# A change to a kernel

A Trainium2 kernel in raw Bass. Each change is traced through the code before it is run; then its result is given, and at the end why.

## The inputs

From the reference program:

~~~python
kernel_name = 'mk_adaln_d1_jaxref_r8_5c7f53'
~~~

The reference program's inputs, by name, type and shape:

~~~text
L0_attn_x: float32 [2, 1024, 128]
L0_attn_q_w: float32 [128, 128]
L0_attn_q_b: float32 [128]
L0_attn_k_w: float32 [128, 128]
L0_attn_k_b: float32 [128]
L0_attn_v_w: float32 [128, 128]
L0_attn_v_b: float32 [128]
L0_attn_o_w: float32 [128, 128]
L0_attn_o_b: float32 [128]
L0_ffn_gate_w: float32 [128, 8]
L0_ffn_w1: float32 [8, 128, 256]
L0_ffn_b1: float32 [8, 256]
L0_ffn_w2: float32 [8, 256, 128]
L0_ffn_b2: float32 [8, 128]
L0_ffn_ln_g: float32 [8, 128]
L0_ffn_ln_b: float32 [8, 128]
L0_c: float32 [2, 128]
L0_wmod: float32 [128, 768]
~~~

## The kernel

This version passes the check below. Parts that the changes do not touch are left out, as marked.

~~~python
import numpy as np
import concourse.bass as bass
from concourse import mybir
from contextlib import ExitStack
BATCH, SEQ, D = 2, 1024, 128
HEADS, DH, WINDOW = 16, 8, 32
EXPERTS, FF = 8, 256
P = 128
STEP = 256
TILES = STEP // P
STEPS = BATCH * SEQ // STEP
PER_BATCH = SEQ // STEP
BLK = WINDOW
KEYS = 2 * BLK
NBLK = STEP // BLK
GROUPS, HG = 4, 4
GC = HG * DH
QUARTERS = GROUPS
PAIRS = NBLK // 2
UNITS = NBLK
ROW = BLK + SEQ
CH = FF // P
HALF = EXPERTS // 2
VP = DH + 1
LN1_EPS, LN2_EPS, FFN_EPS = 1e-5, 1e-5, 1e-6
def build(nc, t, out):
    fp32, f32r = mybir.dt.float32, mybir.dt.float32r
    bf16, fp16, u32 = mybir.dt.bfloat16, mybir.dt.float16, mybir.dt.uint32
    ALU = mybir.AluOpType
    ACT = mybir.ActivationFunctionType
    AX = mybir.AxisListType.X
    ctx = ExitStack()
    with ctx:
        def sb(name, shape, dt=fp32):
            return ctx.enter_context(nc.sbuf_tensor(name, shape, dt))
        def sem(name):
            return ctx.enter_context(nc.semaphore(name))
        X = sb("x_tokens", [P, STEPS * TILES, D])
        PACKS = {"mod": ((("cT", (BATCH,)), ("w_mod", (6, D))), P),
# ... lines 40 to 56 left out
        cT, w_mod, ident, b_qk, w_qk = part["cT"], part["w_mod"], part["ident"], part["b_qk"], part["w_qk"]
        w_v, headmask, b_v, w_o = part["w_v"], part["headmask"], part["b_v"], part["w_o"]
        rep, maskf = part["rep"], part["masks"]
        center, iota, w_gate, b1 = part["center"], part["iota"], part["w_gate"], part["b1"]
# ... lines 61 to 90 left out
        ln_bG = sb("ln_bG", [P, BATCH, D])
# ... lines 92 to 113 left out
        h2_lo = sb("h2_lo", [P, 2, STEP], f32r)
        gsc = sb("gsc", [P, TILES, EXPERTS])
        gtop = sb("gtop", [P, TILES, 8])
        gidx = sb("gidx", [P, TILES, 8], u32)
        gidf = sb("gidf", [P, TILES, 2])
        gdif = sb("gdif", [P, TILES])
        gexp = sb("gexp", [P, TILES])
        gden = sb("gden", [P, TILES])
        gw = sb("gw", [P, TILES, 2])
        wsel = sb("wsel", [P, TILES, 2, EXPERTS])
        wexp = sb("wexp", [P, TILES, EXPERTS])
        wexpT = sb("wexpT", [P, STEP])
        hid = sb("hid", [P, EXPERTS, CH, STEP])
        zsq = sb("zsq", [P, 2, HALF * D])
        zss = sb("zss", [P, 2, HALF])
        zvar = sb("zvar", [P, 2, HALF])
# ... lines 130 to 133 left out
        def bank(name, shape=(P, 512), dt=fp32):
            return ctx.enter_context(nc.psum_tensor(name, list(shape), dt))
        S = [bank("score0"), bank("score1"), bank("score2"), bank("score3")]
        U = [bank("turns0"), bank("turns1")]
        zB = [bank("z0"), bank("z1")]
# ... lines 139 to 151 left out
        q_proj, q_ready, v_proj, v_ready = sem("q_proj"), sem("q_ready"), sem("v_proj"), sem("v_ready")
        scored, shifted, exped = sem("scored"), sem("shifted"), sem("exped")
        p_turned, p_out, pv_done = sem("p_turned"), sem("p_out"), sem("pv_done")
        attn_ready, o_done, x1_s = sem("attn_ready"), sem("o_done"), sem("x1_s")
        stats2, rstd2_s, xn2_s, x2T_s = sem("stats2"), sem("rstd2_s"), sem("xn2_s"), sem("x2T_s")
        h2_s, h2T_s = sem("h2_s"), sem("h2T_s")
        gate_done, g_out, gdif_s, gexp_s, wexp_s = sem("gate_done"), sem("g_out"), sem("gdif_s"), sem("gexp_s"), sem("wexp_s")
        wT_done, wT_out, lnb_done, lnb_out = sem("wT_done"), sem("wT_out"), sem("lnb_done"), sem("lnb_out")
        up_done, gelu_s, z_done, sq_s = sem("up_done"), sem("gelu_s"), sem("z_done"), sem("sq_s")
        ss_s, coef_s, u_done, y_s = sem("ss_s"), sem("coef_s"), sem("u_done"), sem("y_s")
        stored, b_o_s, xb_s = sem("stored"), sem("b_o_s"), sem("xb_s")
        bias_o, bias_o_s = sem("bias_o"), sem("bias_o_s")
        ss_act = sem("ss_act")
        y_last = sem("y_last")
        w2_mean_s = sem("w2_mean_s")
        mask_s, set_idle = sem("mask_s"), sem("set_idle")
        block = ctx.enter_context(nc.Block())
        def bc(ap, dim, n):
            return ap.unsqueeze(dim).to_broadcast([*ap.shape[:dim], n, *ap.shape[dim:]])
        def z_bank(f, q):
            return S[q] if f == STEPS - 1 and q > 1 else zB[q % 2]
        def here(n):
            return n // PER_BATCH, n % PER_BATCH * STEP
        def by_key(ap):
            return ap.rearrange("p (u k) -> p u k", k=KEYS)
        def steps(front, body):
            front(0)
            for i in range(STEPS + 1):
                body(i, i < STEPS, i > 0, i + 1 < STEPS)
        class Chain:
            def __init__(self, eng, s):
                self.eng, self.s, self.n = eng, s, 0
            def link(self, ins):
                self.n += 1
                ins.then_inc(self.s, 1)
                self.eng.wait_ge(self.s, self.n)
        F_LOADS = [(b2, "b2"), (ln_b, "ln_b")]
        ALL_F = 16 * (len(F_LOADS) + 1)
        x_view = t["x"].rearrange("b (n p) d -> p (b n) d", p=P)
        out_view = out.rearrange("b (n p) d -> p (b n) d", p=P)
        def whole(a):
            return a[tuple(slice(None) for _ in a.shape)]
        @block.sync
        def _(sp):
            def load_pack(name, signal):
                sp.dma_start(packs[name][:, :], t["pack_" + name]).then_inc(signal, 16)
# ... lines 198 to 243 left out
            def rstd_front(n):
                pool.wait_ge(stats1, n + 1)
                cn.link(g.tensor_scalar(var1[:, :], mv1[:, :, 1], LN1_EPS, None, ALU.add))
                g.tensor_tensor(rstd1[:, :], var1[:, :], mhalf[:, 0:TILES], ALU.pow).then_inc(rstd1_s, 1)
            def add_b_o(n):
                pool.wait_ge(xn1_s, n + 1)
                if n == 0:
                    pool.wait_ge(b_o_s, 1)
                xs = X[:, TILES * n:TILES * (n + 1), :]
                g.tensor_tensor(xs, xs, bc(b_oG[:, n // PER_BATCH, :], 1, TILES), ALU.add).then_inc(xb_s, 1)
# ... lines 254 to 269 left out
            def add_experts(f, q):
                half, tt = q // 2, q % 2
                at = half * HALF
                pool.wait_ge(u_done, 4 * f + q + 1)
                for n in (2, 1):
                    cf.link(g.tensor_tensor(ypart[:, tt, at:at + n, :], ypart[:, tt, at:at + n, :],
                                            ypart[:, tt, at + n:at + 2 * n, :], ALU.add))
                if half == 1:
                    cf.link(g.tensor_tensor(ypart[:, tt, 0, :], ypart[:, tt, 0, :], ypart[:, tt, at, :], ALU.add))
                    pool.wait_ge(lnb_out, f + 1)
                    if tt == 0:
                        if f > 0:
                            pool.wait_ge(stored, 16 * f)
                    last = g.tensor_tensor(yout[:, tt, :], ypart[:, tt, 0, :], X[:, TILES * f + tt, :], ALU.add)
                    if tt == 1:
                        last.then_inc(y_s, 1)
                    elif f == STEPS - 1:
                        last.then_inc(y_last, 1)
            def rstd_second(i):
                pool.wait_ge(stats2, i + 1)
                ca.link(g.tensor_scalar(var2[:, :], mv2[:, :, 1], LN2_EPS, None, ALU.add))
                g.tensor_tensor(rstd2[:, :], var2[:, :], mhalf[:, 0:TILES], ALU.pow).then_inc(rstd2_s, 1)
            def low_w1(h):
                if h == 0:
                    pool.wait_ge(w1_hi_s, 1)
                ee = slice(h * HALF // 2, (h + 1) * HALF // 2)
                g.tensor_tensor(w1_lo[:, ee, :, :], w1[:, ee, :, :], w1_hi[:, ee, :, :].bitcast(fp32),
                                ALU.subtract).then_inc(w1_lo_s, 1)
            def set_w2():
                pool.wait_ge(w2_mean_s, 1)
                for q in range(4):
                    rows = slice(q * EXPERTS * CH // 4, (q + 1) * EXPERTS * CH // 4)
                    g.tensor_tensor(w2[:, rows, :], w2[:, rows, :], bc(w2_mean[:, rows], 2, D),
                                    ALU.subtract).then_inc(w2_s, 1)
            def gated_ln(b):
                if b == 0:
                    pool.wait_ge(gates_s, 1)
                    pool.wait_ge(loaded_f, ALL_F)
                g.tensor_tensor(ln_gG[:, b, :, :], ln_g[:, :, :], bc(gates[:, b, 1, :], 1, EXPERTS), ALU.mult)
                g.tensor_tensor(ln_bG[0:EXPERTS, b, :], ln_b[:, :], gates[0:EXPERTS, b, 1, :], ALU.mult).then_inc(lng_s, 1)
            def front(n):
                rstd_front(n)
                rstd_front(n + 1)
                for h in range(4):
                    low_w1(h)
                set_w2()
            def body(i, att, ffn, nxt):
                n, f = i + 1, i - 1
                if nxt and i > 0:
                    rstd_front(n)
                if ffn:
                    coefficients(f, 0)
                if ffn:
                    coefficients(f, 1)
                if i == 0:
                    add_b_o(0)
                if nxt:
                    add_b_o(n)
                if ffn and att:
                    add_experts(f, 1)
                    add_experts(f, 0)
                if att:
                    rstd_second(i)
                if ffn:
                    coefficients(f, 2)
                if i == 0:
                    pool.wait_ge(h2_s, 1)
                    gated_ln(0)
                    gated_ln(1)
                if ffn:
                    coefficients(f, 3)
                if ffn and att:
                    add_experts(f, 2)
                    add_experts(f, 3)
                if i == STEPS:
                    add_experts(f, 0)
                    add_experts(f, 2)
            steps(front, body)
        @block.scalar
        def _(act):
# ... lines 350 to 353 left out
            def take_hT(n):
                act.wait_ge(xT_s, n + 1)
                b, at = here(n)
                a.activation(hT[:, b, at + BLK:at + BLK + STEP], U[0][:, 0:STEP], ACT.Identity, bias=modT[:, 0, b:b + 1],
                             scale=modT[:, 1, b:b + 1]).then_inc(hT_s, 1)
            def take_k(n):
                act.wait_ge(k_proj, n + 1)
                b, at = here(n)
                a.activation(kT[:, b, at + BLK:at + BLK + STEP], U[1][:, 0:STEP], ACT.Identity,
                             bias=b_qk[:, 1:2]).then_inc(k_ready, 1)
            def take_v(n):
                act.wait_ge(v_proj, n + 1)
                if n == 0:
                    act.wait_ge(set_pool, 4)
                if n > 1:
                    act.wait_ge(pv_done, 4 * n - 4)
                for half in range(2):
                    rows = slice(half * KEYS, (half + 1) * KEYS)
                    last = a.activation(v_bd[rows, n % 2, :, :, half, 0:DH].rearrange("p b h d -> p (b h) d"),
                                        U[1][rows, :].rearrange("p (m d) -> p m d", d=DH), ACT.Copy)
                last.then_inc(v_ready, 1)
            def exp(i, s):
                act.wait_ge(shifted, 4 * i + s + 1)
                if 4 * i + s - 3 > 0:
                    act.wait_ge(p_turned, 4 * i + s - 3)
                a.activation(prob[:, s, :], sdif[:, s, :], ACT.Exp, scale=float(DH) ** -0.5).then_inc(exped, 1)
            def take_probT(i, s):
                act.wait_ge(p_turned, 4 * i + s + 1)
                if 4 * i + s - 1 > 0:
                    act.wait_ge(pv_done, 4 * i + s - 1)
                a.activation(probT[:, s % 2, :], S[s][:, :], ACT.Copy).then_inc(p_out, 1)
            def square(f, q):
                act.wait_ge(z_done, 4 * f + q + 1)
                if f > 0:
                    act.wait_ge(ss_s, 2 * f)
                a.activation(zsq[:, q % 2, :], z_bank(f, q)[:, :], ACT.Square).then_inc(sq_s, 1)
            def exp_weight(f):
                act.wait_ge(gdif_s, f + 1)
                a.activation(gexp[:, :], gdif[:, :], ACT.Exp).then_inc(gexp_s, 1)
            def square_sum(f, q):
                act.wait_ge(z_done, 4 * f + q + 1)
                if 4 * f + q - 1 > 0:
                    act.wait_ge(coef_s, 4 * f + q - 1)
                for e in range(HALF):
                    last = a.activation(zsq[:, q % 2, e * D:(e + 1) * D], z_bank(f, q)[:, e * D:(e + 1) * D], ACT.Square,
                                        accum_out=zss[:, q % 2, e:e + 1])
                last.then_inc(ss_act, 1)
            def gelu_table():
                a.activation(table[:, :], one[:, :], ACT.Gelu)
            def gelu(i, e):
                act.wait_ge(up_done, 8 * i + e + 1)
                if e == 0:
                    if i > 0:
                        act.wait_ge(z_done, 4 * i)
                for c in range(CH):
                    last = a.activation(hid[:, e, c, :], U[(e + 1) % 2][:, c * STEP:(c + 1) * STEP], ACT.Gelu,
                                        bias=b1[:, e, c:c + 1])
                last.then_inc(gelu_s, 1)
            def front(n):
                act.wait_ge(set_att, 1)
                take_hT(n)
                take_k(n)
                take_v(n)
                act.wait_ge(loaded_ffn, 16)
                a.activation(ones_r[:, :], ones[:, :], ACT.Copy)
                a.activation(center_r[:, :], center[:, :], ACT.Copy)
                act.wait_ge(loaded_w1, 16)
                a.activation(w1_hi[:, :, :, :], w1[:, :, :, :], ACT.Copy).then_inc(w1_hi_s, 1)
            def body(i, att, ffn, nxt):
                n, f = i + 1, i - 1
                if i == STEPS:
                    exp_weight(f)
                    square_sum(f, 0)
                    square_sum(f, 1)
                    square_sum(f, 2)
                    square_sum(f, 3)
                if att:
                    exp(i, 0)
                if ffn and att:
                    exp_weight(f)
                if att:
                    exp(i, 1)
                    take_probT(i, 0)
                    exp(i, 2)
                if ffn and att:
                    square(f, 0)
                if att:
                    take_probT(i, 1)
                    exp(i, 3)
                    take_probT(i, 2)
                if nxt:
                    take_hT(n)
                if ffn and att:
                    square(f, 1)
                if att:
                    take_probT(i, 3)
                if nxt:
                    take_k(n)
                if nxt:
                    take_v(n)
                if ffn and att:
                    square_sum(f, 2)
                if att:
                    gelu_table()
                if ffn and att:
                    square_sum(f, 3)
                if att:
                    gelu(i, 0)
                    gelu(i, 1)
                    gelu(i, 2)
                    gelu(i, 3)
                    gelu(i, 4)
                    gelu(i, 5)
                    gelu(i, 6)
                    gelu(i, 7)
            steps(front, body)
        @block.vector
        def _(dve):
# ... lines 472 to 474 left out
            def split(hi, lo, src):
                pre.link(v.tensor_copy(hi, src))
                return v.tensor_tensor(lo, src, hi.bitcast(fp32), ALU.subtract)
            def norm_stats(chain, at, mv):
                for tt in range(TILES):
                    last = v.bn_stats(stats[:, tt, :], X[:, at + tt, :])
                chain.link(last)
                for tt in range(TILES):
                    last = v.bn_aggr(mv[:, tt, :], stats[:, tt, :])
                return last
            def normed(dst, at, mv, rstd):
                for tt in range(TILES):
                    last = v.tensor_scalar(dst[:, tt, :], X[:, at + tt, :],
                                           mv[:, tt, 0:1], rstd[:, tt:tt + 1], ALU.subtract, ALU.mult)
                return last
            def stats_front(n):
                dve.wait_ge(loaded_x if n == 0 else loaded_rest, 16)
                norm_stats(cn, TILES * n, mv1).then_inc(stats1, 1)
            def normed_front(n):
                dve.wait_ge(rstd1_s, n + 1)
                if n > 0:
                    dve.wait_ge(xT_s, n)
                normed(xn1, TILES * n, mv1, rstd1).then_inc(xn1_s, 1)
            def mask_q(n):
                dve.wait_ge(q_proj, n + 1)
                if n > 0:
                    dve.wait_ge(scored, n)
                for h in range(HG):
                    last = v.tensor_scalar(q_st[:, :, h, :], U[0][:, 0:STEP].rearrange("p (b q) -> p b q", q=BLK),
                                           b_qk[:, 0:1], headmask[:, h:h + 1], ALU.add, ALU.mult)
                last.then_inc(q_ready, 1)
            def shift(i, s):
                dve.wait_ge(scored, i + 1)
                sc = by_key(S[s][:, :])
                ca.link(v.reduce_max(smax[:, s % 2, :], sc, axis=AX))
                if 4 * i + s - 3 > 0:
                    dve.wait_ge(exped, 4 * i + s - 3)
                v.tensor_tensor(by_key(sdif[:, s, :]), sc, bc(smax[:, s % 2, :], 2, KEYS),
                                ALU.subtract).then_inc(shifted, 1)
            def take_pv(i):
                dve.wait_ge(pv_done, 4 * i + 4)
                pv = S[0][:, 0:NBLK * GROUPS * VP].rearrange("p (u v) -> p u v", v=VP)
                ca.link(v.reciprocal(rden[:, :], pv[:, :, DH]))
                ca.link(v.tensor_tensor(attn[:, :, :], pv[:, :, 0:DH], bc(rden[:, :], 2, DH), ALU.mult))
            def weights(f):
                dve.wait_ge(gexp_s, f + 1)
                cf.link(v.tensor_scalar(gden[:, :], gexp[:, :], 1.0, None, ALU.add))
                cf.link(v.reciprocal(gw[:, :, 0], gden[:, :]))
                cf.link(v.tensor_tensor(gw[:, :, 1], gexp[:, :], gw[:, :, 0], ALU.mult))
                for tt in range(TILES):
                    for j in range(2):
                        last = v.tensor_scalar(wsel[:, tt, j, :], iota[:, :], gidf[:, tt, j:j + 1],
                                               gw[:, tt, j:j + 1], ALU.is_equal, ALU.mult)
                cf.link(last)
                if f > 0:
                    dve.wait_ge(coef_s, 4 * f)
                if f > 0:
                    dve.wait_ge(wT_done, f)
                v.tensor_tensor(wexp[:, :, :], wsel[:, :, 0, :], wsel[:, :, 1, :], ALU.add).then_inc(wexp_s, 1)
            def weights_T(f):
                dve.wait_ge(wT_done, f + 1)
                if f > 0:
                    dve.wait_ge(lnb_done, f)
                if f == 0:
                    dve.wait_ge(pad_s, 1)
                v.tensor_copy(wexpT[0:EXPERTS, :], U[1][0:EXPERTS, 0:STEP]).then_inc(wT_out, 1)
            def add_ln_b(f):
                dve.wait_ge(lnb_done, f + 1)
                xs = X[:, TILES * f:TILES * (f + 1), :]
                v.tensor_tensor(xs, xs, U[1][:, STEP:2 * STEP].rearrange("p (a d) -> p a d", d=D), ALU.add).then_inc(lnb_out, 1)
            def zsum(f, q):
                dve.wait_ge(sq_s, 2 * f + q + 1)
                if 4 * f + q - 1 > 0:
                    dve.wait_ge(coef_s, 4 * f + q - 1)
                v.reduce_sum(zss[:, q % 2, :], zsq[:, q % 2, :].rearrange("p (e d) -> p e d", d=D),
                             axis=AX).then_inc(ss_s, 1)
            def scale(f, q, part=None):
                half, tt, b = q // 2, q % 2, f // PER_BATCH
                dve.wait_ge(coef_s, 4 * f + q + 1)
                if q == 0:
                    if f > 0:
                        dve.wait_ge(y_s, f)
                    if f == 0 or f == PER_BATCH:
                        dve.wait_ge(lng_s, b + 1)
                for e in range(HALF) if part is None else range(2 * part, 2 * part + 2):
                    ee = half * HALF + e
                    last = v.scalar_tensor_tensor(ypart[:, tt, ee, :], z_bank(f, q)[:, e * D:(e + 1) * D],
                                                  zcoef[:, q % 2, e:e + 1], ln_gG[:, b, ee, :], ALU.mult, ALU.mult)
                if part != 0:
                    last.then_inc(u_done, 1)
            def add_experts(f, q):
                half, tt = q // 2, q % 2
                at = half * HALF
                dve.wait_ge(u_done, 4 * f + q + 1)
                for n in (2, 1):
                    cf.link(v.tensor_tensor(ypart[:, tt, at:at + n, :], ypart[:, tt, at:at + n, :],
                                            ypart[:, tt, at + n:at + 2 * n, :], ALU.add))
                if half == 1:
                    cf.link(v.tensor_tensor(ypart[:, tt, 0, :], ypart[:, tt, 0, :], ypart[:, tt, at, :], ALU.add))
                    dve.wait_ge(stored, 16 * f)
                    v.tensor_tensor(yout[:, tt, :], ypart[:, tt, 0, :], X[:, TILES * f + tt, :],
                                    ALU.add).then_inc(y_s, 1)
            def take_gate(i):
                dve.wait_ge(gate_done, i + 1)
                v.tensor_copy(gsc[:, :, :], U[0][:, 0:TILES * EXPERTS].rearrange("p (a e) -> p a e", e=EXPERTS)
                              ).then_inc(g_out, 1)
            def top_two(i):
                dve.wait_ge(g_out, i + 1)
                for tt in range(TILES):
                    last = v.max(gtop[:, tt, :], gsc[:, tt, :])
                ca.link(last)
                for tt in range(TILES):
                    last = v.max_index(gidx[:, tt, :], gtop[:, tt, :], gsc[:, tt, :])
                ca.link(last)
                v.tensor_copy(gidf[:, :, :], gidx[:, :, 0:2])
                if i > 0:
                    dve.wait_ge(gexp_s, i)
                v.tensor_tensor(gdif[:, :], gtop[:, :, 1], gtop[:, :, 0], ALU.subtract).then_inc(gdif_s, 1)
            def turn_attn(i):
                if i > 0:
                    dve.wait_ge(o_done, i)
                v.transpose(attnT[:, :], attn[:, :, :].rearrange("p n d -> p (n d)")).then_inc(attn_ready, 1)
            def add_attn(i):
                dve.wait_ge(o_done, i + 1)
                dve.wait_ge(xb_s, i + 1)
                xs = X[:, TILES * i:TILES * (i + 1), :]
                v.tensor_tensor(xs, xs, S[1][:, 0:STEP].rearrange("p (a d) -> p a d", d=D), ALU.add).then_inc(x1_s, 1)
                dve.wait_ge(x1_s, i + 1)
                norm_stats(ca, TILES * i, mv2).then_inc(stats2, 1)
            def normed_second(i):
                dve.wait_ge(rstd2_s, i + 1)
                if i > 0:
                    dve.wait_ge(x2T_s, i)
                normed(xn2, TILES * i, mv2, rstd2).then_inc(xn2_s, 1)
            def take_h2T(i):
                b = i // PER_BATCH
                dve.wait_ge(x2T_s, i + 1)
                v.tensor_scalar(h2T[:, :], U[1][:, 0:STEP], modT[:, 3, b:b + 1],
                                modT[:, 2, b:b + 1], ALU.mult, ALU.add).then_inc(h2T_s, 1)
                dve.wait_ge(h2T_s, i + 1)
                ca.link(v.tensor_copy(h2_hi[:, i % 2, :], h2T[:, :]))
                v.tensor_tensor(h2_lo[:, i % 2, :], h2T[:, :], h2_hi[:, i % 2, :].bitcast(fp32),
                                ALU.subtract).then_inc(h2_s, 1)
# ... lines 618 to 621 left out
            pre.link(v.reciprocal(silu_den[:, :], silu_den[:, :]))
            v.tensor_tensor(silu[:, :], cT[:, :], silu_den[:, :], ALU.mult).then_inc(silu_s, 1)
            stats_front(0)
            normed_front(0)
# ... lines 626 to 630 left out
            def set_masks():
                dve.wait_ge(loaded_mask, 16)
                v.tensor_copy(rep16[:, :], rep[:, :])
                v.tensor_copy(mask16[:, :, :], maskf[:, :, :]).then_inc(mask_s, 1)
            gate_ps = zB[0][:, :].rearrange("p (b k d) -> p b k d", b=BATCH, k=2)
            flat = "p b k d -> p (b k d)"
            def set_gates_abs():
                v.tensor_scalar(gate_sign[:, :, :, :], gate_ps, 0.0, 2.0, ALU.is_ge, ALU.mult)
                pre.link(v.tensor_scalar(gates[:, :, :, :], gate_ps, -1.0, 0.25, ALU.mult, ALU.max))
            def set_gates():
                pre.link(v.tensor_tensor(gates[:, :, :, :], gate_ps, gates[:, :, :, :], ALU.max))
                v.scalar_tensor_tensor(gates[:, :, :, :].rearrange(flat), gate_sign[:, :, :, :].rearrange(flat),
                                       -1.0, gates[:, :, :, :].rearrange(flat), ALU.add, ALU.mult).then_inc(gates_s, 1)
            def gated_w_o():
                dve.wait_ge(gates_s, 1)
                v.tensor_tensor(w_oG[:, :, :], bc(w_o[:, :], 1, BATCH), gates[:, :, 0, :], ALU.mult)
            def gated_b_o():
                dve.wait_ge(bias_o_s, 1)
                v.tensor_tensor(b_oG[:, :, :], bc(b_o[:, :], 1, BATCH), gates[:, :, 0, :], ALU.mult).then_inc(b_o_s, 1)
            def sum_b_o():
                dve.wait_ge(loaded_bo, 16)
                dve.wait_ge(bias_o, 1)
                v.tensor_tensor(b_o[:, :], b_o[:, :], zB[0][:, 0:D], ALU.add).then_inc(bias_o_s, 1)
            def set_ffn_bias():
                dve.wait_ge(loaded_f, ALL_F)
                pre.link(v.reduce_sum(b2_mean[:, :], b2[:, :], axis=AX))
                pre.link(v.tensor_scalar(b2_mean[:, :], b2_mean[:, :], 1.0 / D, None, ALU.mult))
                pre.link(v.tensor_scalar(b2[:, :], b2[:, :], b2_mean[:, :], None, ALU.subtract))
                split(b2_high[:, :], b2_low[:, :], b2[:, :]).then_inc(set_b2, 1)
            def set_w2_mean():
                dve.wait_ge(loaded_w2, 16)
                pre.link(v.reduce_sum(w2_mean[:, :], w2[:, :, :], axis=AX))
                v.tensor_scalar(w2_mean[:, :], w2_mean[:, :], 1.0 / D, None, ALU.mult).then_inc(w2_mean_s, 1)
            def front(n):
                set_masks()
# ... lines 666 to 676 left out
                shift(n, 2)
                shift(n, 3)
                set_w2_mean()
                set_ffn_bias()
            def body(i, att, ffn, nxt):
                n, f = i + 1, i - 1
                if ffn and att:
                    weights(f)
                    zsum(f, 0)
                    weights_T(f)
                if nxt and i > 0:
                    normed_front(n)
                if ffn and att:
                    add_ln_b(f)
                    scale(f, 0)
                    zsum(f, 1)
                if nxt:
                    mask_q(n)
                if att:
                    take_pv(i)
                    turn_attn(i)
                if ffn and att:
                    scale(f, 1)
                if att:
                    add_attn(i)
                    normed_second(i)
                    take_h2T(i)
                if ffn and att:
                    scale(f, 2, 0)
                if att:
                    take_gate(i)
                if ffn and att:
                    scale(f, 2, 1)
                if att:
                    top_two(i)
                if ffn and att:
                    scale(f, 3)
                if i + 2 < STEPS:
                    stats_front(n + 1)
                if nxt:
                    for s in range(GROUPS):
                        shift(n, s)
                if i == STEPS:
                    weights(f)
                    weights_T(f)
                    scale(f, 0)
                    scale(f, 1)
                    add_ln_b(f)
                    scale(f, 2)
                    add_experts(f, 1)
                    scale(f, 3)
                    add_experts(f, 3)
            steps(front, body)
        @block.tensor
        def _(pe):
            mm, tr = nc.tensor.matmul, nc.tensor.transpose
            def three(outp, a_hi, a_lo, b_hi, b_lo):
                mm(outp, a_hi, b_hi, start=True, stop=False)
                mm(outp, a_hi, b_lo, start=False, stop=False)
                return mm(outp, a_lo, b_hi, start=False, stop=True)
            def keep_warm(count):
                for _ in range(count):
                    mm(zB[1][:, :], idle[:, 0:P], idle[:, :], start=True, stop=True)
            def keep_warm_last(count):
                pe.wait_ge(gelu_s, 8 * (STEPS - 1))
                for _ in range(count):
                    mm(U[0][:, :], idle[:, 0:P], idle[:, :], start=True, stop=True)
# ... lines 744 to 755 left out
            last.then_inc(set_pe, 1)
            def turn_x(n):
                if n == 0:
                    pe.wait_ge(loaded_proj, 16)
                pe.wait_ge(xn1_s, n + 1)
                if 8 * n - 8 > 0:
                    pe.wait_ge(gelu_s, 8 * n - 8)
                for tt in range(TILES):
                    last = tr(U[0][:, tt * P:(tt + 1) * P], xn1[:, tt, :], ident[:, :])
                last.then_inc(xT_s, 1)
            def proj_k(n):
                pe.wait_ge(hT_s, n + 1)
                if n > 1:
                    pe.wait_ge(lnb_out, n - 1)
                b, at = here(n)
                mm(U[1][:, 0:STEP], w_qk[:, 1, :], hT[:, b, at + BLK:at + BLK + STEP], start=True,
                   stop=True).then_inc(k_proj, 1)
            def proj_q(n):
                pe.wait_ge(hT_s, n + 1)
                b, at = here(n)
                mm(U[0][:, 0:STEP], w_qk[:, 0, :], hT[:, b, at + BLK:at + BLK + STEP], start=True,
                   stop=True).then_inc(q_proj, 1)
            def proj_v(n):
                pe.wait_ge(k_ready, n + 1)
                b, at = here(n)
                for m in range(PAIRS):
                    for half in range(2):
                        key = at + (2 * m + half) * BLK
                        last = mm(U[1][half * KEYS:(half + 1) * KEYS, m * D:(m + 1) * D], hT[:, b, key:key + KEYS],
                                  w_v[:, :], start=True, stop=True)
                last.then_inc(v_proj, 1)
            def up(i, e):
                if e == 0:
                    if i == 0:
                        pe.wait_ge(w1_lo_s, 4)
                    pe.wait_ge(h2_s, i + 1)
                if e == 1:
                    pe.wait_ge(g_out, i + 1)
                if e > 1:
                    pe.wait_ge(gelu_s, 8 * i + e - 1)
                for c in range(CH):
                    last = three(U[(e + 1) % 2][:, c * STEP:(c + 1) * STEP], w1_hi[:, e, c, :], w1_lo[:, e, c, :],
                                 h2_hi[:, i % 2, :], h2_lo[:, i % 2, :])
                last.then_inc(up_done, 1)
# ... lines 800 to 821 left out
            def turn(i, s):
                pe.wait_ge(exped, 4 * i + s + 1)
                for m in range(PAIRS):
                    last = tr(S[s][:, m * P:(m + 1) * P], prob[:, s, m * P:(m + 1) * P], ident[:, :])
                last.then_inc(p_turned, 1)
            def values(i, s):
                pe.wait_ge(p_out, 4 * i + s + 1)
                if s == 0:
                    pe.wait_ge(v_ready, i + 1)
                pv = S[0][:, 0:NBLK * GROUPS * VP].rearrange("p (b g v) -> p b g v", g=GROUPS, v=VP)
                for m in range(PAIRS):
                    for h in range(HG):
                        last = mm(pv[h * BLK:(h + 1) * BLK, 2 * m:2 * m + 2, s, :],
                                  probT[:, s % 2, m * P + h * BLK:m * P + (h + 1) * BLK],
                                  v_bd[:, i % 2, m, HG * s + h, :, :], start=True, stop=True)
                last.then_inc(pv_done, 1)
            def bias_of_v():
                pe.wait_ge(gates_s, 1)
                mm(zB[0][:, 0:D], b_v[:, :].to_broadcast([P, P]), w_o[:, :], start=True, stop=True).then_inc(bias_o, 1)
            def down(f, q, part):
                half, tt = q // 2, q % 2
                if part == 0:
                    down_start(f, q)
                for e in range(part * HALF // 2, (part + 1) * HALF // 2):
                    ee = half * HALF + e
                    for c in range(CH):
                        last = mm(z_bank(f, q)[:, e * D:(e + 1) * D], hid[:, ee, c, tt * P:(tt + 1) * P],
                                  w2[:, ee * CH + c, :], start=False, stop=e == HALF - 1 and c == CH - 1,
                                  skip_group_check=True)
                if part == 1:
                    last.then_inc(z_done, 1)
            def down_start(f, q):
                if f == 0 and q == 0:
                    pe.wait_ge(bias_o_s, 1)
                    pe.wait_ge(w2_s, 4)
                    pe.wait_ge(b2_moved, 32)
                half, tt = q // 2, q % 2
                pe.wait_ge(gelu_s, 8 * f + HALF * (half + 1))
                if f == STEPS - 1 and q > 1:
                    pe.wait_ge(p_out, 4 * STEPS)
                else:
                    if 4 * f + q - 1 > 0:
                        pe.wait_ge(u_done, 4 * f + q - 1)
                bank, tok = z_bank(f, q), slice(tt * P, (tt + 1) * P)
                by_e = bank[:, :].rearrange("p (e d) -> p e d", d=D)
                mm(by_e, h2_hi[:, f % 2, tok], bc(center_r[:, :], 1, HALF), start=True, stop=False, skip_group_check=True)
                mm(by_e, h2_lo[:, f % 2, tok], bc(center_r[:, :], 1, HALF), start=False, stop=False, skip_group_check=True)
                mm(by_e, ones_r[:, :], b2_rows[:, half * HALF:(half + 1) * HALF, :], start=False, stop=False,
                   skip_group_check=True)
            def turn_weights(f):
                pe.wait_ge(wexp_s, f + 1)
                pe.wait_ge(gelu_s, 8 * f + 7)
                for tt in range(TILES):
                    last = tr(U[1][0:EXPERTS, tt * P:(tt + 1) * P], wexp[:, tt, :], ident[:, :])
                last.then_inc(wT_done, 1)
            def ln_b_sum(f):
                if f == 0 or f == PER_BATCH:
                    pe.wait_ge(lng_s, f // PER_BATCH + 1)
                pe.wait_ge(wT_out, f + 1)
                for tt in range(TILES):
                    last = mm(U[1][:, STEP + tt * D:STEP + (tt + 1) * D], wexpT[:, tt * P:(tt + 1) * P], ln_bG[:, f // PER_BATCH, :],
                              start=True, stop=True)
                last.then_inc(lnb_done, 1)
            def out_proj(i):
                pe.wait_ge(attn_ready, i + 1)
                for tt in range(TILES):
                    last = mm(S[1][:, tt * D:(tt + 1) * D], attnT[:, tt * P:(tt + 1) * P], w_oG[:, i // PER_BATCH, :],
                              start=True, stop=True)
                last.then_inc(o_done, 1)
            def turn_x2(i):
                pe.wait_ge(xn2_s, i + 1)
                if i + 1 < STEPS:
                    pe.wait_ge(v_ready, i + 2)
                else:
                    pe.wait_ge(lnb_out, i)
                for tt in range(TILES):
                    last = tr(U[1][:, tt * P:(tt + 1) * P], xn2[:, tt, :], ident[:, :])
                last.then_inc(x2T_s, 1)
            def gate(i):
                pe.wait_ge(h2T_s, i + 1)
                if i + 1 < STEPS:
                    pe.wait_ge(q_ready, i + 2)
                else:
                    pe.wait_ge(gelu_s, 8 * i)
                for tt in range(TILES):
                    last = mm(U[0][:, tt * EXPERTS:(tt + 1) * EXPERTS], h2T[:, tt * P:(tt + 1) * P], w_gate[:, :],
                              start=True, stop=True)
                last.then_inc(gate_done, 1)
            def front(n):
                turn_x(n)
                keep_warm(3)
                proj_k(n)
                proj_q(n)
                pe.wait_ge(loaded_att, 16)
                keep_warm(2)
                proj_v(n)
                bias_of_v()
                keep_warm(2)
                pe.wait_ge(mask_s, 1)
                scores(n)
            def body(i, att, ffn, nxt):
                n, f = i + 1, i - 1
                if ffn and att:
                    down(f, 0, 0)
                    down(f, 0, 1)
                if i == 0:
                    keep_warm(8)
                if att:
                    turn(i, 0)
                if ffn and att:
                    down(f, 1, 0)
                if i == 0:
                    keep_warm(2)
                if att:
                    turn(i, 1)
                if ffn:
                    turn_weights(f)
                if i == STEPS:
                    down(f, 3, 0)
                    down(f, 3, 1)
                if i == 0:
                    keep_warm(2)
                if att:
                    values(i, 0)
                if i == STEPS - 1:
                    keep_warm_last(2)
                if att:
                    turn(i, 2)
                if ffn and att:
                    down(f, 1, 1)
                if nxt:
                    turn_x(n)
                if ffn:
                    ln_b_sum(f)
                if att:
                    values(i, 1)
                    turn(i, 3)
                    values(i, 2)
                if nxt:
                    proj_k(n)
# ... lines 962 to 988 left out
                if att:
                    up(i, 0)
                    up(i, 1)
                    up(i, 2)
                    up(i, 3)
                    up(i, 4)
                if att:
                    up(i, 5)
                if i == STEPS - 1:
                    down(i, 0, 0)
                if att:
                    up(i, 6)
                if i == STEPS - 1:
                    down(i, 0, 1)
                if att:
                    up(i, 7)
                if i == STEPS - 1:
                    down(i, 1, 0)
                    down(i, 1, 1)
                    down(i, 2, 0)
                    down(i, 2, 1)
            steps(front, body)
def kernel(**inputs):
    import concourse.bacc as bacc
    from concourse.bass_utils import run_bass_kernel_spmd
    def a(name):
        return np.asarray(inputs["L0_" + name])
# ... lines 1016 to 1021 left out
    masks = np.tile(np.stack([first, inner], 1), (GROUPS, 1, 1))
    f4 = np.float32
    arrays = {
# ... lines 1025 to 1027 left out
        "ident": np.eye(P, dtype=f4), "rep": np.tile(np.eye(BLK, dtype=f4), (GROUPS, HG)), "masks": masks.astype(f4),
# ... lines 1029 to 1036 left out
    def pack(rows, *names):
        cols = [arrays.pop(name) for name in names]
        return np.concatenate([np.concatenate([c.reshape(c.shape[0], -1), np.zeros((rows - c.shape[0], c[0].size), f4)])
                               for c in cols], 1)
# ... lines 1041 to 1046 left out
    dram = {name: nc.dram_tensor(f"in_{name}", x.shape, mybir.dt.from_np(x.dtype), kind="ExternalInput").ap()
            for name, x in arrays.items()}
    out = nc.dram_tensor("out_x", (BATCH, SEQ, D), mybir.dt.float32, kind="ExternalOutput").ap()
# ... lines 1050 to 1053 left out
~~~

## The check

Each version is built for the chip and then run in the instruction-level simulator with its race detector on. The run must end, and the outputs must be finite and agree with the reference within bounds. A version can fail by a data race, a semaphore race, a deadlock, NaN or inf, wrong values, a read of memory that it has not written, or a refusal by the build. The simulator fills memory that was never written with NaN and refuses most reads of bytes that still belong to an earlier tile.

## Change 1, to the kernel above

~~~diff
--- before.py
+++ after.py
@@ -117,9 +117,9 @@
         gidx = sb("gidx", [P, TILES, 8], u32)
         gidf = sb("gidf", [P, TILES, 2])
         gdif = sb("gdif", [P, TILES])
-        gexp = sb("gexp", [P, TILES])
-        gden = sb("gden", [P, TILES])
+        gtanh = sb("gtanh", [P, TILES])
         gw = sb("gw", [P, TILES, 2])
+        chosen = sb("chosen", [P, TILES, 2, EXPERTS])
         wsel = sb("wsel", [P, TILES, 2, EXPERTS])
         wexp = sb("wexp", [P, TILES, EXPERTS])
         wexpT = sb("wexpT", [P, STEP])
@@ -155,7 +155,7 @@
         attn_ready, o_done, x1_s = sem("attn_ready"), sem("o_done"), sem("x1_s")
         stats2, rstd2_s, xn2_s, x2T_s = sem("stats2"), sem("rstd2_s"), sem("xn2_s"), sem("x2T_s")
         h2_s, h2T_s = sem("h2_s"), sem("h2T_s")
-        gate_done, g_out, gdif_s, gexp_s, wexp_s = sem("gate_done"), sem("g_out"), sem("gdif_s"), sem("gexp_s"), sem("wexp_s")
+        gate_done, g_out, gdif_s, gtanh_s, wexp_s = sem("gate_done"), sem("g_out"), sem("gdif_s"), sem("gtanh_s"), sem("wexp_s")
         wT_done, wT_out, lnb_done, lnb_out = sem("wT_done"), sem("wT_out"), sem("lnb_done"), sem("lnb_out")
         up_done, gelu_s, z_done, sq_s = sem("up_done"), sem("gelu_s"), sem("z_done"), sem("sq_s")
         ss_s, coef_s, u_done, y_s = sem("ss_s"), sem("coef_s"), sem("u_done"), sem("y_s")
@@ -170,6 +170,8 @@
             return ap.unsqueeze(dim).to_broadcast([*ap.shape[:dim], n, *ap.shape[dim:]])
         def z_bank(f, q):
             return S[q] if f == STEPS - 1 and q > 1 else zB[q % 2]
+        def weight_banks(i):
+            return (S[0], S[1]) if i == STEPS - 1 else (zB[0], zB[1])
         def here(n):
             return n // PER_BATCH, n % PER_BATCH * STEP
         def by_key(ap):
@@ -387,9 +389,9 @@
                 if f > 0:
                     act.wait_ge(ss_s, 2 * f)
                 a.activation(zsq[:, q % 2, :], z_bank(f, q)[:, :], ACT.Square).then_inc(sq_s, 1)
-            def exp_weight(f):
-                act.wait_ge(gdif_s, f + 1)
-                a.activation(gexp[:, :], gdif[:, :], ACT.Exp).then_inc(gexp_s, 1)
+            def tanh_weight(i):
+                act.wait_ge(gdif_s, i + 1)
+                a.activation(gtanh[:, :], gdif[:, :], ACT.Tanh, scale=0.5).then_inc(gtanh_s, 1)
             def square_sum(f, q):
                 act.wait_ge(z_done, 4 * f + q + 1)
                 if 4 * f + q - 1 > 0:
@@ -422,15 +424,12 @@
             def body(i, att, ffn, nxt):
                 n, f = i + 1, i - 1
                 if i == STEPS:
-                    exp_weight(f)
                     square_sum(f, 0)
                     square_sum(f, 1)
                     square_sum(f, 2)
                     square_sum(f, 3)
                 if att:
                     exp(i, 0)
-                if ffn and att:
-                    exp_weight(f)
                 if att:
                     exp(i, 1)
                     take_probT(i, 0)
@@ -461,6 +460,7 @@
                     gelu(i, 0)
                     gelu(i, 1)
                     gelu(i, 2)
+                    tanh_weight(i)
                     gelu(i, 3)
                     gelu(i, 4)
                     gelu(i, 5)
@@ -517,15 +517,12 @@
                 ca.link(v.reciprocal(rden[:, :], pv[:, :, DH]))
                 ca.link(v.tensor_tensor(attn[:, :, :], pv[:, :, 0:DH], bc(rden[:, :], 2, DH), ALU.mult))
             def weights(f):
-                dve.wait_ge(gexp_s, f + 1)
-                cf.link(v.tensor_scalar(gden[:, :], gexp[:, :], 1.0, None, ALU.add))
-                cf.link(v.reciprocal(gw[:, :, 0], gden[:, :]))
-                cf.link(v.tensor_tensor(gw[:, :, 1], gexp[:, :], gw[:, :, 0], ALU.mult))
-                for tt in range(TILES):
-                    for j in range(2):
-                        last = v.tensor_scalar(wsel[:, tt, j, :], iota[:, :], gidf[:, tt, j:j + 1],
-                                               gw[:, tt, j:j + 1], ALU.is_equal, ALU.mult)
-                cf.link(last)
+                dve.wait_ge(gtanh_s, f + 1)
+                cf.link(v.tensor_tensor(chosen[:, :, :, :], bc(bc(iota[:, :], 1, 2), 1, TILES),
+                                        bc(gidf[:, :, :], 3, EXPERTS), ALU.is_equal))
+                v.tensor_scalar(gw[:, :, 0], gtanh[:, :], -0.5, 0.5, ALU.mult, ALU.add)
+                cf.link(v.tensor_scalar(gw[:, :, 1], gtanh[:, :], 0.5, 0.5, ALU.mult, ALU.add))
+                cf.link(v.tensor_tensor(wsel[:, :, :, :], chosen[:, :, :, :], bc(gw[:, :, :], 3, EXPERTS), ALU.mult))
                 if f > 0:
                     dve.wait_ge(coef_s, 4 * f)
                 if f > 0:
@@ -537,11 +534,11 @@
                     dve.wait_ge(lnb_done, f)
                 if f == 0:
                     dve.wait_ge(pad_s, 1)
-                v.tensor_copy(wexpT[0:EXPERTS, :], U[1][0:EXPERTS, 0:STEP]).then_inc(wT_out, 1)
+                v.tensor_copy(wexpT[0:EXPERTS, :], weight_banks(f)[0][0:EXPERTS, 0:STEP]).then_inc(wT_out, 1)
             def add_ln_b(f):
                 dve.wait_ge(lnb_done, f + 1)
                 xs = X[:, TILES * f:TILES * (f + 1), :]
-                v.tensor_tensor(xs, xs, U[1][:, STEP:2 * STEP].rearrange("p (a d) -> p a d", d=D), ALU.add).then_inc(lnb_out, 1)
+                v.tensor_tensor(xs, xs, weight_banks(f)[1][:, 0:STEP].rearrange("p (a d) -> p a d", d=D), ALU.add).then_inc(lnb_out, 1)
             def zsum(f, q):
                 dve.wait_ge(sq_s, 2 * f + q + 1)
                 if 4 * f + q - 1 > 0:
@@ -586,9 +583,9 @@
                 for tt in range(TILES):
                     last = v.max_index(gidx[:, tt, :], gtop[:, tt, :], gsc[:, tt, :])
                 ca.link(last)
-                v.tensor_copy(gidf[:, :, :], gidx[:, :, 0:2])
+                ca.link(v.tensor_copy(gidf[:, :, :], gidx[:, :, 0:2]))
                 if i > 0:
-                    dve.wait_ge(gexp_s, i)
+                    dve.wait_ge(gtanh_s, i)
                 v.tensor_tensor(gdif[:, :], gtop[:, :, 1], gtop[:, :, 0], ALU.subtract).then_inc(gdif_s, 1)
             def turn_attn(i):
                 if i > 0:
@@ -680,14 +677,11 @@
                 set_ffn_bias()
             def body(i, att, ffn, nxt):
                 n, f = i + 1, i - 1
-                if ffn and att:
-                    weights(f)
-                    zsum(f, 0)
-                    weights_T(f)
                 if nxt and i > 0:
                     normed_front(n)
                 if ffn and att:
-                    add_ln_b(f)
+                    zsum(f, 0)
+                if ffn and att:
                     scale(f, 0)
                     zsum(f, 1)
                 if nxt:
@@ -711,17 +705,23 @@
                     top_two(i)
                 if ffn and att:
                     scale(f, 3)
+                if att:
+                    weights(i)
                 if i + 2 < STEPS:
                     stats_front(n + 1)
+                if att:
+                    weights_T(i)
                 if nxt:
-                    for s in range(GROUPS):
-                        shift(n, s)
+                    shift(n, 0)
+                    shift(n, 1)
+                if att:
+                    add_ln_b(i)
+                if nxt:
+                    shift(n, 2)
+                    shift(n, 3)
                 if i == STEPS:
-                    weights(f)
-                    weights_T(f)
                     scale(f, 0)
                     scale(f, 1)
-                    add_ln_b(f)
                     scale(f, 2)
                     add_experts(f, 1)
                     scale(f, 3)
@@ -765,8 +765,6 @@
                 last.then_inc(xT_s, 1)
             def proj_k(n):
                 pe.wait_ge(hT_s, n + 1)
-                if n > 1:
-                    pe.wait_ge(lnb_out, n - 1)
                 b, at = here(n)
                 mm(U[1][:, 0:STEP], w_qk[:, 1, :], hT[:, b, at + BLK:at + BLK + STEP], start=True,
                    stop=True).then_inc(k_proj, 1)
@@ -857,6 +855,10 @@
                     pe.wait_ge(b2_moved, 32)
                 half, tt = q // 2, q % 2
                 pe.wait_ge(gelu_s, 8 * f + HALF * (half + 1))
+                if f < STEPS - 1 and q == 0:
+                    pe.wait_ge(wT_out, f + 1)
+                if f < STEPS - 1 and q == 1:
+                    pe.wait_ge(lnb_out, f + 1)
                 if f == STEPS - 1 and q > 1:
                     pe.wait_ge(p_out, 4 * STEPS)
                 else:
@@ -870,16 +872,23 @@
                    skip_group_check=True)
             def turn_weights(f):
                 pe.wait_ge(wexp_s, f + 1)
-                pe.wait_ge(gelu_s, 8 * f + 7)
+                if f == STEPS - 1:
+                    pe.wait_ge(x1_s, f + 1)
+                elif f > 0:
+                    pe.wait_ge(u_done, 4 * f - 1)
+                else:
+                    pe.wait_ge(bias_o_s, 1)
                 for tt in range(TILES):
-                    last = tr(U[1][0:EXPERTS, tt * P:(tt + 1) * P], wexp[:, tt, :], ident[:, :])
+                    last = tr(weight_banks(f)[0][0:EXPERTS, tt * P:(tt + 1) * P], wexp[:, tt, :], ident[:, :])
                 last.then_inc(wT_done, 1)
             def ln_b_sum(f):
                 if f == 0 or f == PER_BATCH:
                     pe.wait_ge(lng_s, f // PER_BATCH + 1)
                 pe.wait_ge(wT_out, f + 1)
+                if 0 < f < STEPS - 1:
+                    pe.wait_ge(u_done, 4 * f)
                 for tt in range(TILES):
-                    last = mm(U[1][:, STEP + tt * D:STEP + (tt + 1) * D], wexpT[:, tt * P:(tt + 1) * P], ln_bG[:, f // PER_BATCH, :],
+                    last = mm(weight_banks(f)[1][:, tt * D:(tt + 1) * D], wexpT[:, tt * P:(tt + 1) * P], ln_bG[:, f // PER_BATCH, :],
                               start=True, stop=True)
                 last.then_inc(lnb_done, 1)
             def out_proj(i):
@@ -892,8 +901,6 @@
                 pe.wait_ge(xn2_s, i + 1)
                 if i + 1 < STEPS:
                     pe.wait_ge(v_ready, i + 2)
-                else:
-                    pe.wait_ge(lnb_out, i)
                 for tt in range(TILES):
                     last = tr(U[1][:, tt * P:(tt + 1) * P], xn2[:, tt, :], ident[:, :])
                 last.then_inc(x2T_s, 1)
@@ -926,6 +933,8 @@
                     down(f, 0, 1)
                 if i == 0:
                     keep_warm(8)
+                if nxt and i > 0:
+                    turn_x(n)
                 if att:
                     turn(i, 0)
                 if ffn and att:
@@ -934,8 +943,6 @@
                     keep_warm(2)
                 if att:
                     turn(i, 1)
-                if ffn:
-                    turn_weights(f)
                 if i == STEPS:
                     down(f, 3, 0)
                     down(f, 3, 1)
@@ -949,10 +956,8 @@
                     turn(i, 2)
                 if ffn and att:
                     down(f, 1, 1)
-                if nxt:
+                if nxt and i == 0:
                     turn_x(n)
-                if ffn:
-                    ln_b_sum(f)
                 if att:
                     values(i, 1)
                     turn(i, 3)
@@ -992,17 +997,24 @@
                     up(i, 2)
                     up(i, 3)
                     up(i, 4)
+                    if i < STEPS - 1:
+                        turn_weights(i)
                 if att:
                     up(i, 5)
                 if i == STEPS - 1:
                     down(i, 0, 0)
                 if att:
                     up(i, 6)
+                    if i == STEPS - 1:
+                        turn_weights(i)
+                    else:
+                        ln_b_sum(i)
                 if i == STEPS - 1:
                     down(i, 0, 1)
                 if att:
                     up(i, 7)
                 if i == STEPS - 1:
+                    ln_b_sum(i)
                     down(i, 1, 0)
                     down(i, 1, 1)
                     down(i, 2, 0)
~~~

### Trace

1. Hunks in order.
 - `gexp`, `gden` become `gtanh`, plus new `chosen` [P,2,2,8]; semaphore `gexp_s` becomes `gtanh_s`.
 - `weight_banks(i)`: zB[0], zB[1] for i<7, S[0], S[1] for i=7.
 - ACT: `exp_weight(f)` leaves; `tanh_weight(i)` sits between gelu 2 and gelu 3.
 - DVE `weights`: four new ops. `weights_T`, `add_ln_b` read the new banks. `top_two` links the `gidf` copy and waits `gtanh_s`.
 - DVE body: `normed_front(n)` first; `weights(i)`, `weights_T(i)`, `add_ln_b(i)` at the end of body i.
 - PE: `proj_k` and `turn_x2` lose `lnb_out` waits; `down_start`, `turn_weights`, `ln_b_sum` get new ones; `turn_x(n)` moves up for i>0; `turn_weights(i)` and `ln_b_sum(i)` go among the ups.

2. Constants: STEP=256, TILES=2, STEPS=8, PER_BATCH=4. Partly left out: body, coefficients, front, kernel, scores. Their unseen lines are not guessed at.

3. Arithmetic. `gdif` = second − first = d. Before, weight 0 was 1/(1+e^d) and weight 1 was e^d/(1+e^d). With h = tanh(d/2), from `scale=0.5`, these are 0.5−0.5h and 0.5+0.5h. The two `tensor_scalar` lines compute exactly that, so the values agree.

4. Shapes. `bc(iota,1,2)` is [P,2,8], then `bc(…,1,TILES)` is [P,2,2,8]. `bc(gidf,3,8)` is [P,2,2,8], with indices tt, j, e on both sides. `gw` broadcasts the same way. Is a tensor_tensor with three free dimensions legal? The Trainium skill's page on Vector scalar operands names its layout as three 3-D patterns without an immediate, and partitions travel as a separate channel count in the SBUF page's account. None of these ops needs an immediate. All operands are fp32 in SBUF from partition 0. Net growth is 120 bytes per partition.

5. Hazards within DVE. `chosen` is linked before use; `gidf` is now linked by `ca.link`. The gw[...,0] write is not linked, but the gw[...,1] op after it on the same queue is linked, so the wait follows an intervening op and a later completion on a FIFO engine. `wsel` is linked before the `wexp` add. `gtanh` is overwritten by `tanh_weight(i)` only after `gdif_s` i+1, which comes after `weights(i-1)` in DVE order, past its links. `gdif` is rewritten only after `gtanh_s` i. These close.

6. `wexp` lifetime. `weights(i)` waits `coef_s` 4i and `wT_done` i. The first means all four coefficients of step i−1 are formed; for i=3 that is 12, reached in body 3 by coefficients(2,3). `scale(2,3)`, just ahead on DVE, waits the same value, so no new stall arises.

7. zB[0] for 0<i<7. Can `turn_weights(i)` overwrite a live z? It waits `u_done` 4i−1. For i=3 this is 11, meaning `scale(2,2)` is complete, the last reader of that bank; ACT's `square_sum(2,2)` precedes it through `coef_s`. For i=0, `bias_o_s` 1 follows `sum_b_o`'s read of zB[0]. The next z writer, `down_start(i,0)`, waits `wT_out` i+1, given by the copy that reads the transpose.

8. zB[1] for 0<i<7. `ln_b_sum(i)` waits `u_done` 4i, so `scale(i-1,3)` has read zB[1]. `down_start(i,1)` waits `lnb_out` i+1, after `add_ln_b(i)` read columns 0:256. In trip 0, the printed zB[1] accesses are PE's own `keep_warm`, kept in order; `wT_out` 1 also follows DVE's front. Each output has start=True on disjoint columns, so the second start clears written-bits without removing data.

9. Trip 7. `turn_weights(7)` writes S[0] after `x1_s` 8: `take_pv(7)` and `add_attn(7)` both finished their reads, and `take_probT(7,0)` precedes them through pv_done. `ln_b_sum(7)` writes S[1] after `wT_out` 8, later than `add_attn(7)`. z steps 2 and 3 of step 7 use S[2] and S[3], hence no overlap. Meanwhile `down(7,0,0)` uses zB[0], after `wT_out` 7 was awaited in body 7's `down(6,0)` and `u_done` 27.

10. Removed waits on U[1]. `proj_k(n)` must follow `gelu(i-1,6)`, which reads U[1]. `turn_x(n)`, earlier on PE, waits `gelu_s` 8i, covering it. `turn_x2(7)` has no `turn_x` in its body; `keep_warm_last` waits `gelu_s` 56 first, and `xn2_s` 8 depends on ACT work after those gelus. No U[1] reader of the old weights remains, so dropping `lnb_out` loses nothing.

11. Earlier `turn_x(n)`. It writes U[0] after `xn1_s` n+1 and gelu_s 8i. The last U[0] reader of step i−1 is `gelu(i-1,7)`, number 8i. On the printed lines, the next U[0] users follow `take_hT` or q_ready; `keep_warm_last` occurs only at i=7, where nxt is false.

12. Is there a cycle at the start of body i? PE stops in `turn_x(n)` for `normed_front(n)`. DVE runs that before `zsum(f,0)`, whose `sq_s` comes after PE's `turn(i,0)`. Had it stayed after `zsum`, the queues would lock; the printed order avoids it. `normed_front` needs pool's `rstd_front(n)`, whose stats were made in body i−1. Pool's earlier `add_experts(i-2,3)` needs `lnb_out` i−1, given in DVE body i−2.

13. Is there a cycle at the end of body i? `tanh_weight(i)` needs `top_two(i)`, which needs scale(f,2) and the gate, both independent of gelu 3. PE's `up(i,4)` needs gelu 2 only, before tanh. `turn_weights(i)` then needs `weights(i)`; `weights_T` needs `turn_weights`; `ln_b_sum` needs `wT_out`; `add_ln_b` needs `lnb_done`. `shift(n,0)` and `shift(n,1)` between them need only `scored` and older `exped`. At i=7, `turn_weights(7)` precedes `ln_b_sum(7)`, and `down(7,0)` needs gelu 4 of 8, available after tanh.

14. Trip 0 of `ln_b_sum` needs `lng_s` 1, now within body 0. Pool reaches `gated_ln(0)` after `h2_s` 1, which DVE gives before the ups, so that is reachable. `pad_s` is set in left-out lines; its ordering before `weights_T(0)` is still waited for.

15. X. `add_ln_b(i)` runs after `add_attn(i)` and both norm reads on DVE; pool and DVE `add_experts` read X after `lnb_out` i+1 or later in DVE order. The added value is therefore neither early in LN2 nor missing from the output.

16. Weighing: no fault found on printed lines. The riskiest new access is PE writing zB[0] in mid-step, closed by `pe.wait_ge(u_done, 4 * f - 1)` and by `pe.wait_ge(wT_out, f + 1)` on the way back. The remaining risk lies in left-out lines. The forecast is a pass.

Verdict before the run: it passes the check (chance of passing: 86 in 100).

### Result

The version passed the check.

## Why change 1 passed

A near version deadlocked:

~~~text
DeadlockException: Deadlock detected!
simulate(): machine quiescent with 8 timeline(s) still parked — deadlock:
  Core 0: PE waits for DVE, DVE waits for ACT, ACT waits for PE.
  Core 0: PE is stuck at I-2649 (EventSemaphore, just before kernel.py:764): xn1_s (Sem134) is 2 and must be >= 3. DVE I-1478 (TensorScalarPtr, kernel.py:487) would add 1, but comes 3 instructions after I-1474, where DVE is stuck; 5 more instructions would add to it.
  Core 0: DVE is stuck at I-1474 (TensorReduce, kernel.py:546): sq_s (Sem170) is 0 and must be >= 1. ACT I-759 (Activation, kernel.py:391) would add 1, but comes 4 instructions after I-753, where ACT is stuck; 13 more instructions would add to it.
[cut]
~~~

From that version to this one:

~~~diff
--- before.py
+++ after.py
@@ -678,8 +678,8 @@
             def body(i, att, ffn, nxt):
                 n, f = i + 1, i - 1
-                if ffn and att:
-                    zsum(f, 0)
                 if nxt and i > 0:
                     normed_front(n)
+                if ffn and att:
+                    zsum(f, 0)
                 if ffn and att:
                     scale(f, 0)
~~~

The easiest place to break is the head of each middle body. The change moves `turn_x(n)` on PE ahead of `turn(i, 0)`, so PE waits there on `xn1_s`, which only DVE's `normed_front(n)` raises. DVE therefore must not first wait for anything that depends on `turn(i, 0)`. `zsum(f, 0)` does: its `sq_s` comes from ACT's `square(f, 0)`, queued behind `take_probT(i, 0)`, which waits on `p_turned` from `turn(i, 0)`. The version puts `normed_front(n)` ahead of `zsum(f, 0)`, so the circle stays open.

The near version has those two calls swapped, and it stopped at i = 1, n = 2. PE needs `xn1_s` >= 3 and has 2. DVE sits in the reduce with `sq_s` 0, needing 1. ACT is four instructions short of the square; its own wait is cut from the message, likely `take_probT(1, 0)` needing `p_turned` 5.

The rule comes from the code and the message: each queue stops at its wait, so the increment must not lie behind a wait that needs the stopped engine. The old kernel also ran `zsum(f, 0)` first, but there `turn_x(n)` came after `turn(i, 0)`, `turn(i, 1)` and `turn(i, 2)`, which protected it. The bank and X orders also hold on printed waits.

The trace in hindsight. The forecast was right. Step 12 decided it: it named the PE and DVE sides of the circle, with `sq_s` coming after `turn(i,0)`, and said that with `normed_front(n)` after `zsum` "the queues would lock", which the near run shows. Recounted: 120 bytes of growth, `coef_s` 12, `u_done` 11 and 27, `gelu_s` 56. Steps 11, 13 and 14 lean partly on left-out lines: the remaining users of U[0], where `down(f, 3)` stands on PE, and who sets `pad_s`. The pass settles these for the simulator, as it does the build's acceptance of the operands in step 4. A chip run is not run.

To carry over. When a wait is moved earlier on one engine's queue, follow the increment it needs back through the producer's queue, and check that no instruction ahead of it waits, even through a third engine, on work now queued behind the moved wait.
